# A change to a kernel

A Trainium2 kernel in Tile. Each change is traced through the code before it is run; then its result is given, and at the end why.

## The inputs

The reference program's inputs, by name, type and shape:

~~~text
x: float32 [64, 1024, 14, 14]
L0_conv_w1: float32 [256, 1024, 1, 1]
L0_conv_b1: float32 [256]
L0_conv_g1: float32 [256]
L0_conv_be1: float32 [256]
L0_conv_w2: float32 [256, 256, 3, 3]
L0_conv_b2: float32 [256]
L0_conv_g2: float32 [256]
L0_conv_be2: float32 [256]
L0_conv_w3: float32 [1024, 256, 1, 1]
L0_conv_b3: float32 [1024]
L0_conv_g3: float32 [1024]
L0_conv_be3: float32 [1024]
L0_conv_residual_scale: float32 [1]
L1_conv_w1: float32 [256, 1024, 1, 1]
L1_conv_b1: float32 [256]
L1_conv_g1: float32 [256]
L1_conv_be1: float32 [256]
L1_conv_w2: float32 [256, 256, 3, 3]
L1_conv_b2: float32 [256]
L1_conv_g2: float32 [256]
L1_conv_be2: float32 [256]
L1_conv_w3: float32 [1024, 256, 1, 1]
L1_conv_b3: float32 [1024]
L1_conv_g3: float32 [1024]
L1_conv_be3: float32 [1024]
L1_conv_residual_scale: float32 [1]
~~~

## The kernel

This version passes the check below. Parts that the changes do not touch are left out, as marked.

~~~python
import itertools
from contextlib import ExitStack
from functools import partial
import concourse.bass as bass
import concourse.tile as tile
from concourse import masks, mybir
from concourse._compat import with_exitstack
FP = mybir.dt.float32
AF = mybir.ActivationFunctionType
ALU = mybir.AluOpType
P = 128
N, C, H, W = 64, 1024, 14, 14
HW = H * W
M = 256
CS = C // P
MS = M // P
G = 2
T = N // G
PX = G * HW
WH = W // 2
EPS = 1e-5
NPX = N * HW
CH = 2
NT = NPX // (CH * P)
NZT = 4
LAG = 14
GI = 8
NG = N // GI
GPX = GI * HW
RT, NF, NK = 4, 6, 5
LINE = GI * W
BUFS = dict(u=3, t=3, r=4, sums=4, ms=3, f=2)
D0, D1D2, D3, D1, D2 = range(NK)
B1, G1, BE1, B2, G2, BE2 = (MS * i for i in range(6))
B3, G3, BE3 = (6 * MS + CS * i for i in range(3))
RS = 6 * MS + 3 * CS
NPAR = RS + 1
NROW = M
@with_exitstack
def bottlenecks(ctx: ExitStack, tc: tile.TileContext, x, w1s, w2s, w3s, pars, out):
    nc = tc.nc
    keep = ctx.enter_context(tc.tile_pool(name="keep", bufs=1))
    small = ctx.enter_context(tc.tile_pool(name="small", bufs=2))
    dram = ctx.enter_context(tc.tile_pool(name="dram", bufs=1, space=bass.MemoryType.DRAM))
    y_all = keep.tile([P, MS, NPX], FP, tag="y", name="y")
    y_grp = y_all.rearrange("p s (g h l) -> p s g h l", g=NG, h=H)
    mids = [dram.tile([P, CS * PX], FP, tag=f"mid{t}", name=f"mid{t}") for t in range(T)]
    us = [
        [dram.tile([P, MS, MS, NK, P], FP, tag=f"u{b}_{i}", name=f"u{b}_{i}") for i in range(NF)] for b in range(2)
    ]
    def two(t, s):
        j = t % (GI // G)
        return y_grp[:, s, t // (GI // G), :, j * G * W : (j + 1) * G * W]
    class Psum:
        def __init__(self, scope, cycle, **bufs):
            self.pool = scope.enter_context(tc.tile_pool(name="psum", bufs=1, space=bass.MemoryType.PSUM))
            self.cycle, self.bufs = itertools.cycle(cycle), bufs
        def tile(self, n=PX, tag=None):
            tag = tag or next(self.cycle)
            return self.pool.tile([P, 512], FP, tag=tag, name=tag, bufs=self.bufs.get(tag, 1))[:, :n]
    def load_x(pool, b, t, parts=1):
        xt = pool.tile([P, CS, PX], FP, tag="x", name=f"x_{b}_{t}")
        n = CS // parts
        for i in range(parts):
            nc.sync.dma_start(
                out=xt[:, i * n : (i + 1) * n, :].rearrange("p s f -> p (s f)"),
                in_=(x[t] if b == 0 else mids[t])[:, i * n * PX : (i + 1) * n * PX],
            )
        return xt
    def load_w1(pool, b):
        w = pool.tile([P, MS, 2, CS // 2, P], FP, tag="w1", name=f"w1_{b}")
        for h in range(2):
            for o in range(MS):
                nc.scalar.dma_start(out=w[:, o, h], in_=w1s[b][:, o, h])
        return w
    def combine(pool, name, a):
        s = [pool.tile(a[0][0].shape, FP, tag=f"{name}s{i}", name=f"{name}s{i}") for i in range(4)]
        tc.keep_in_program_order(nc.vector.tensor_add(s[0], a[1][0], a[1][1]))
        nc.vector.tensor_sub(s[1], s[0], a[0][0])
        tc.keep_in_program_order(nc.vector.tensor_sub(s[2], a[0][0], a[1][0]))
        nc.vector.tensor_sub(s[3], a[0][1], s[1])
        return a, s
    def combine_w1(pool, w):
        return combine(pool, "w1", [[w[:, o, h] for h in range(2)] for o in range(MS)])
    def combine_w3(pool, w):
        n = CS // 2
        return combine(pool, "w3", [[w[:, s, o * n : (o + 1) * n] for s in range(MS)] for o in range(2)])
    def load_w3(pool, b):
        w = pool.tile([P, MS, CS, P], FP, tag="w3", name=f"w3_{b}")
        nc.sync.dma_start(out=w, in_=w3s[b])
        return w
    def matmul(*args, **kw):
        tc.keep_in_program_order(nc.tensor.matmul(*args, **kw))
    def filters(b, s, o, spare):
        first, second = spare
        w = 3 * P
        g = first[:, : 3 * w].rearrange("p (r m) -> p r m", r=3)
        even, quad = first[:, 3 * w : 4 * w], first[:, 4 * w : 5 * w]
        nc.sync.dma_start(out=g, in_=w2s[b][:, s, o])
        tc.keep_in_program_order(nc.vector.tensor_add(even, g[:, 0], g[:, 2]))
        nc.scalar.activation(even, even, AF.Copy, scale=-1.0 / 6)
        tc.keep_in_program_order(
            nc.vector.scalar_tensor_tensor(quad, g[:, 2], 4.0, g[:, 0], ALU.mult, ALU.add)
        )
        nc.scalar.activation(quad, quad, AF.Copy, scale=1.0 / 24)
        n = NK * P
        for i in range(NF):
            u = second[:, (i - 1) * n : i * n] if 0 < i < NF - 1 else first[:, 3 * w :][:, (2 * w if i == 0 else 0) :]
            u = u[:, :n].rearrange("p (k m) -> p k m", k=NK)
            r = u[:, 0:3, :].rearrange("p k m -> p (k m)")
            if i in (0, NF - 1):
                nc.scalar.activation(r, g[:, 0 if i == 0 else 2], AF.Copy, scale=0.25 if i == 0 else 1.0)
            else:
                base, by = ((even, -1.0 / 6), (even, 1.0 / 6), (quad, 1.0 / 12), (quad, -1.0 / 12))[i - 1]
                nc.vector.scalar_tensor_tensor(r, g[:, 1], by, base, ALU.mult, ALU.add)
            nc.vector.tensor_sub(
                u[:, D1 : D2 + 1], u[:, D0 : D3 + 1 : D3 - D0], u[:, D1D2 : D1D2 + 1].to_broadcast([P, 2, P])
            )
            nc.gpsimd.dma_start(out=us[b][i][:, s, o], in_=u)
    class Seven:
        def bank(self, tag):
            return self.psum.tile(self.n, self.prefix + tag)
        def p1(self):
            self.y = self.bank("y")
            yield from self.product(self.y, self.a[0][0], self.b[0][0], True)
            self.after1()
        def p2(self):
            self.x = self.bank("x")
            yield from self.product(self.x, self.a[0][1], self.b[1][0], True)
            self.after2()
        def p3(self):
            yield from self.product(self.p, self.s[3], self.b[1][1], False)
            self.after3()
        def p4(self):
            yield from self.product(self.y, self.a[1][1], self.t4, False)
            self.after4()
        def p5(self):
            self.p = self.bank("p")
            yield from self.product(self.p, self.s[0], self.t1, True)
            self.after5()
        def p6(self):
            yield from self.product(self.y, self.s[1], self.t2, False)
            self.after6()
        def p7(self):
            yield from self.product(self.y, self.s[2], self.t3, False)
            self.after7()
    def stream(items):
        before = None
# ... lines 149 to 163 left out
    def act(*args, **kw):
        tc.keep_in_program_order(nc.scalar.activation(*args, **kw))
    class Conv1(Seven):
        prefix = "a"
        def __init__(self, psum, pool, xs, ts, w1, par, stats):
            self.psum, self.pool, self.ts, self.par, self.stats = psum, pool, ts, par, stats
            self.a, self.s = w1
            self.n = n = len(xs) * PX // 2
            px = [slice(0, n)] * 2 if len(xs) == 2 else [slice(0, n), slice(n, 2 * n)]
            self.b = [
                [xt[:, h * CS // 2 : (h + 1) * CS // 2, p] for xt, p in zip((xs[0], xs[-1]), px)] for h in range(2)
            ]
        def sum(self, i):
            return self.pool.tile([P, CS // 2, self.n], FP, tag=f"at{i}", name=f"at{i}")
        def product(self, bank, w, b, start):
            n = CS // 2
            for i in range(n):
                matmul(bank, w[:, i, :], b[:, i, :], start=start and i == 0, stop=i == n - 1, skip_group_check=True)
                yield
        def saved(self, tag):
            v = self.pool.tile([P, self.n], FP, tag=tag, name=tag)
            act(v, self.y, AF.Copy)
            return v
        def end(self):
            if self.ts[-1] == T - 1 - len(self.ts):
                summarize(self.stats, T // 2 - 1, T - len(self.ts), PX)
        def result(self, o, i, bank, more=None):
            bias = self.par[:, B1 + o : B1 + o + 1]
            if len(self.ts) == 2:
# ... lines 193 to 203 left out
        def after1(self):
            self.u1 = self.saved("au1")
            self.t1, self.t2, self.t3 = (self.sum(i) for i in range(1, 4))
            nc.vector.tensor_sub(self.t3, self.b[1][1], self.b[0][1])
            nc.vector.tensor_add(self.t2, self.t3, self.b[0][0])
            nc.vector.tensor_sub(self.t1, self.b[0][1], self.b[0][0])
        def after2(self):
            self.result(0, 0, self.x, self.u1)
        def after3(self):
            self.result(0, 1, self.p, self.u2)
        def after4(self):
            self.result(1, 0, self.y)
        def after5(self):
            pass
        def after6(self):
            self.u2 = self.saved("au2")
            self.t4 = self.sum(4)
            nc.vector.tensor_sub(self.t4, self.b[1][0], self.t2)
        def after7(self):
            self.result(1, 1, self.p, self.saved("au3"))
    class Conv3(Seven):
        prefix = "c"
        def __init__(self, psum, pool, xt, q, ys, sums, w3, aff, to):
            self.psum, self.pool, self.xt, self.n = psum, pool, xt, PX // 2
            self.o, self.to = (q, q + CS // 2), to
            (a, s), (self.scale, self.shift) = w3, aff
            self.a, self.s = [[w[:, q] for w in row] for row in a], [w[:, q] for w in s]
            self.b, (self.t1, self.t2, self.t3, self.t4) = ys, sums
            self.u12 = pool.tile([P, PX], FP, tag="cu12", name="cu12", bufs=2)
        def product(self, bank, w, b, start):
            matmul(
                bank.rearrange("p (h l) -> p h l", l=G * W), w, b, start=start, stop=True, skip_group_check=True
            )
            yield
        def saved(self, v, row):
            o = self.o[row]
            act(v, self.y, AF.Identity, scale=self.scale[:, o : o + 1])
            return v
        def part(self, row, i):
            return self.xt[:, self.o[row], i * self.n : (i + 1) * self.n]
        def add(self, row, i, bank):
            o, v = self.o[row], self.part(row, i)
            nc.vector.scalar_tensor_tensor(v, bank, self.scale[:, o : o + 1], v, ALU.mult, ALU.add)
        def relu(self, row):
            o = self.o[row]
            v = self.xt[:, o, :]
            act(v, v, AF.Relu, bias=self.shift[:, o : o + 1])
        def after1(self):
            self.saved(self.u12[:, : self.n], 0)
        def after6(self):
            self.saved(self.u12[:, self.n :], 0)
        def after2(self):
            self.add(0, 0, self.x)
        def after5(self):
            self.add(1, 1, self.p)
        def after7(self):
            u3 = self.saved(self.pool.tile([P, self.n], FP, tag="cu3", name="cu3", bufs=2), 1)
            nc.gpsimd.tensor_add(self.part(1, 1), self.part(1, 1), u3)
        def after3(self):
            self.add(0, 1, self.p)
            v = self.xt[:, self.o[0], :]
            nc.gpsimd.tensor_add(v, v, self.u12)
        def after4(self):
            self.add(1, 0, self.y)
        def end(self):
            for row in range(2):
                self.relu(row)
            if self.to is not None:
                nc.scalar.dma_start(out=self.to, in_=self.xt.rearrange("p s f -> p (s f)"))
    def plain_conv1(psum, t, xt, a, par, stats):
        banks = [psum.tile() for o in range(MS)]
        for h in range(2):
            for o, ps in enumerate(banks):
                for s in range(CS // 2):
                    matmul(ps, a[o][h][:, s], xt[:, h * CS // 2 + s], start=h + s == 0, stop=h + s == CS // 2)
        for o, ps in enumerate(banks):
            y = two(t, o)
            nc.scalar.activation(
                y, ps.rearrange("p (h l) -> p h l", h=H), AF.Identity, bias=par[:, B1 + o : B1 + o + 1]
            )
            nc.vector.bn_stats(stats[:, o, t, :], y)
    def norm(s, y, aff):
        scale, shift = aff
        nc.scalar.activation(y, y, AF.Relu, bias=shift[:, s : s + 1], scale=scale[:, s : s + 1])
    def norm_vector(s, y, aff):
        scale, shift = aff
        nc.vector.tensor_scalar(y, y, scale[:, s : s + 1], shift[:, s : s + 1], ALU.mult, ALU.add)
        nc.vector.tensor_scalar(y, y, 0.0, None, ALU.max)
    def conv2(psum, pool, b, par, aff, stats):
        pairs = [(g, p) for g in range(NG) for p in ((1, 2), (3, 4), (0, NF - 1))]
        def rows(g, s, k, first, end):
            return y_grp[:, s, g, 4 * first + k - 1 : 4 * end + k - 4 : 4, :]
        def new(tag):
            return pool.tile([P, MS, RT, LINE], FP, tag=tag, name=tag, bufs=BUFS.get(tag, 1))
        def last(to, g, k, by, s=slice(0, MS)):
            nc.scalar.activation(to[:, s, RT - 1, :], y_grp[:, s, g, 4 * (RT - 1) + k - 1, :], AF.Copy, scale=by)
        def stt(to, a, by, c):
            nc.vector.scalar_tensor_tensor(to, a, by, c, ALU.mult, ALU.add)
        def combine(g, pair, between=None):
            full = RT - 1
            ra, rb = new("r"), new("r")
            made = []
            def ready(r):
                i = pair[len(made)]
                lines = (full if i == NF - 1 else RT) * GI
                r = r.rearrange("p s r (i w) -> p s (r i) w", i=GI)[:, :, :lines]
                sums = pool.tile([P, MS, RT * GI, WH], FP, tag="sums", name="sums", bufs=BUFS["sums"])[:, :, :lines]
                nc.vector.tensor_add(sums, r[:, :, :, WH:], r[:, :, :, :WH])
                u = pool.tile([P, MS, MS, NK, P], FP, tag="u", name="u", bufs=BUFS["u"])
                nc.sync.dma_start(out=u, in_=us[b][i])
                made.append((i, lines, r, sums, u))
            both = slice(0, MS)
            if pair[0] == 1:
                t1, t2 = new("t"), new("t")
                slots = [both] if between is None else [slice(s, s + 1) for s in range(MS)]
                for part in slots:
                    if part.start:
                        between()
                    last(t1, g, 2, -4.0, part)
                    last(t2, g, 1, -4.0, part)
                    for s in range(part.start, part.stop):
                        stt(t1[:, s, :full], rows(g, s, 2, 0, full), -4.0, rows(g, s, 4, 0, full))
                        stt(t2[:, s, :full], rows(g, s, 1, 0, full), -4.0, rows(g, s, 3, 0, full))
                    nc.vector.tensor_add(ra[:, part], t1[:, part], t2[:, part])
                ready(ra)
                nc.vector.tensor_sub(rb, t1, t2)
                ready(rb)
            elif pair[0] == 3:
                t3, t4 = new("t"), new("t")
                last(t3, g, 2, -1.0)
                last(t4, g, 1, -1.0)
                for t, k in ((t3, 4), (t4, 3)):
                    ins = nc.vector.tensor_sub(
                        t[:, :, :full], rows(g, both, k, 0, full), rows(g, both, k - 2, 0, full)
                    )
                    if g == 0:
                        tc.keep_in_program_order(ins)
                stt(ra, t4, 2.0, t3)
                ready(ra)
                stt(rb, t4, -2.0, t3)
                ready(rb)
            else:
                last(ra, g, 2, -5.0)
                for s in range(MS):
                    stt(ra[:, s, :full], rows(g, s, 2, 0, full), -5.0, rows(g, s, 4, 0, full))
                    stt(rb[:, s, :full], rows(g, s, 3, 0, full), -5.0, rows(g, s, 5, 0, full))
                for s in range(MS):
                    stt(ra[:, s, 1:], rows(g, s, 0, 1, RT), 4.0, ra[:, s, 1:])
                    stt(rb[:, s, :full], rows(g, s, 1, 0, full), 4.0, rb[:, s, :full])
                ready(ra)
                ready(rb)
            return made
        def products(made, first):
            done = []
            for i, lines, r, sums, u in made:
                n = lines * WH
                m = psum.tile(2 * RT * GI * WH).rearrange("p (o n) -> p o n", o=MS)
                eos = [psum.tile(2 * RT * GI * WH).rearrange("p (q n) -> p q n", q=2) for o in range(MS)]
                def shared(o, s):
                    nc.tensor.matmul(
                        m[:, o, :n], u[:, s, o, D1D2], sums[:, s].rearrange("p l c -> p (l c)"),
                        start=(s == 0), stop=(s == MS - 1),
                    )
                def columns(o, s, part):
                    odd, even = (eos[o][:, q, :n].rearrange("p (l c) -> p l c", c=WH) for q in range(2))
                    to, k, v = (
                        (odd, D1, r[:, s, :, WH:]),
                        (odd[:, :, : WH - 1], D3, r[:, s, :, WH + 1 :]),
                        (even, D2, r[:, s, :, :WH]),
                        (even[:, :, 1:], D0, r[:, s, :, : WH - 1]),
                    )[part]
                    start = s == 0 and part % 2 == 0
                    stop = s == MS - 1 and part % 2 == 1
                    if by_slot:
                        start, stop = s + part == 0, s == MS - 1 and part == 3
                    nc.tensor.matmul(to, u[:, s, o, k], v, start=start, stop=stop, skip_group_check=by_slot)
                by_slot = first and not done
                if by_slot:
                    order = [(s, o, part) for s in range(MS) for o in range(MS) for part in range(4)]
                    order += [(s, o, None) for o in range(MS) for s in range(MS)]
                else:
                    order = [
                        (s, o, part) for o in range(MS) for part in (None, 0, 1, 2, 3) for s in range(MS)
                    ]
                for s, o, part in order:
                    if part is None:
                        shared(o, s)
                    else:
                        columns(o, s, part)
                ms = pool.tile([P, MS, RT * GI * WH], FP, tag="ms", name="ms", bufs=BUFS["ms"])
                if i == 1:
                    for o in range(MS):
                        nc.scalar.activation(
                            ms[:, o, :n], m[:, o, :n], AF.Identity, bias=par[:, B2 + o : B2 + o + 1]
                        )
                else:
                    nc.scalar.activation(ms[:, :, :n], m[:, :, :n], AF.Copy)
                done.append((n, lines, ms, eos))
            return done
        def column(item, f, o):
            n, lines, ms, eos = item
            nc.vector.tensor_tensor(
                f[:, o].rearrange("p r (i q c) -> p q (r i) c", i=GI, q=2)[:, :, :lines],
                eos[o][:, :, :n].rearrange("p q (l c) -> p q l c", c=WH),
                ms[:, o, None, :n].to_broadcast([P, 2, n]).rearrange("p q (l c) -> p q l c", c=WH),
                ALU.add,
            )
        def finish(g, pair, done, acc):
            fa, fb = new("f"), new("f")
            out_rows = [y_grp[:, :, g, k::4, :] for k in range(4)]
            full = RT - 1
            def stat(o, k):
                nc.vector.bn_stats(stats[:, o, 4 * g + k, :], out_rows[k][:, o])
            if pair[0] in (1, 3):
                for item, f in zip(done, (fa, fb)):
                    for o in range(MS):
                        column(item, f, o)
            if pair[0] == 1:
                acc = new("fa"), new("fb")
                nc.vector.tensor_add(acc[0], fa, fb)
                nc.vector.tensor_sub(acc[1], fa, fb)
            elif pair[0] == 3:
                a, d = acc
                c, e = new("fc"), new("fd")
                nc.vector.tensor_add(c, fa, fb)
                nc.vector.tensor_sub(e, fa, fb)
                for o in range(MS):
                    stt(out_rows[1][:, o], e[:, o], 2.0, d[:, o])
                    stt(out_rows[2][:, o], c[:, o, :full], 4.0, a[:, o, :full])
                nc.vector.tensor_add(a, a, c)
                stt(d[:, :, :full], e[:, :, :full], 8.0, d[:, :, :full])
                for o in range(MS):
                    stat(o, 1)
                    stat(o, 2)
            else:
                for item, f, more, k in zip(done, (fa, fb), acc, (0, 3)):
                    n = RT if k == 0 else full
                    for o in range(MS):
                        column(item, f, o)
                        nc.vector.tensor_add(out_rows[k][:, o], more[:, o, :n], f[:, o, :n])
                        stat(o, k)
                if g == NG - 2:
                    summarize(stats, 4 * (NG // 2), 4 * (NG - 1), GPX // 4)
            return acc
        half = 8
        norm(0, y_grp[:, 0, 0], aff)
        norm_vector(1, y_grp[:, 1, 0, :half], aff)
        ahead = combine(*pairs[0], lambda: norm(1, y_grp[:, 1, 0, half:], aff))
        acc = None
        for k, (g, pair) in enumerate(pairs):
            if pair[0] == 1 and g + 1 < NG:
                for s in range(MS):
                    norm(s, y_grp[:, s, g + 1], aff)
            now, ahead = ahead, combine(*pairs[k + 1]) if k + 1 < len(pairs) else None
            acc = finish(g, pair, products(now, k == 0), acc)
    def conv3(psum, t, o, w3):
        ps = psum.tile()
        for s in range(MS):
            matmul(
                ps.rearrange("p (h l) -> p h l", h=H), w3[:, s, o, :], two(t, s), start=(s == 0), stop=(s == MS - 1)
            )
        return ps
    def gram(psum, pool, aff, crow, beside):
        g0, g1 = psum.tile(M + 1, "cp"), psum.tile(P + 1, "ap")
        zts = [pool.tile([P, CH, M + 1], FP, tag=f"zt{i}", name=f"zt{i}") for i in range(NZT)]
# ... lines 469 to 471 left out
        def products(k, zt):
            for c in range(CH):
                first, last = k == 0 and c == 0, k == NT - 1 and c == CH - 1
                nc.tensor.matmul(g0, zt[:, c, 0:P], zt[:, c, :], start=first, stop=last)
                nc.tensor.matmul(g1, zt[:, c, P:M], zt[:, c, P:], start=first, stop=last)
        before = None
        for k in range(NT):
# ... lines 479 to 486 left out
            tp = psum.tile(CH * M)
# ... lines 488 to 503 left out
    def conv3_stats(psum, one, pool, grams, w3, ccol, mv):
        g0p, g1p = grams
        g0 = one.tile([P, M + 1], FP, tag="g0", name="g0")
        g1 = one.tile([P, P + 1], FP, tag="g1", name="g1")
        off = one.tile([P, P], FP, tag="goff", name="goff")
        nc.vector.tensor_scalar(g0, g0p, 1.0 / NPX, None, ALU.mult)
        nc.scalar.activation(g1, g1p, AF.Copy, scale=1.0 / NPX)
        nc.vector.tensor_scalar(off, g0[:, P:M], 2.0, None, ALU.mult)
        m = one.tile([P, MS, 2], FP, tag="zmean", name="zmean")
# ... lines 513 to 515 left out
        quad = psum.tile(3 * CS, "ax").rearrange("p (o k) -> p o k", k=3)
        ones = one.tile([P, 1], FP, tag="ones", name="ones")
        nc.vector.memset(ones, 1.0)
        half = CS // 2
        q = pool.tile([P, MS, C], FP, tag="x", name="q")
        for h in range(2):
            cols = slice(h * half, (h + 1) * half)
            t0, t1 = psum.tile(half * P), psum.tile(half * P)
# ... lines 524 to 535 left out
        r = small.tile([P, CS, 3], FP, tag="quad", name="quad")
        nc.vector.tensor_copy(r, quad)
        nc.vector.tensor_copy(mv[:, :, 0], r[:, :, 0])
        sq = small.tile([P, CS], FP, tag="sq", name="sq")
        nc.vector.tensor_mul(sq, r[:, :, 1], r[:, :, 1])
        nc.vector.tensor_sub(mv[:, :, 1], r[:, :, 2], sq)
    def residual(psum, pool, b, t, w3, aff, made=()):
        scale, shift = aff
        xt = load_x(pool, b, t)
        to = mids[t] if b == 0 else out[t]
# ... lines 546 to 558 left out
    def fused(psum, pool, xpool, first, w1, w3, aff, par, stats):
        xs = [first, load_x(xpool, 0, 1)]
        def last_convs():
            for t in range(1, T):
# ... lines 563 to 566 left out
                for i in range(4):
                    v = pool.tile([P, PX // 2], FP, tag=f"ct{i}", name=f"ct{i}", bufs=2 if i > 1 else 1)
# ... lines 569 to 576 left out
        def first_convs():
            for t in range(T):
                yield Conv1(psum, pool, xs[t : t + 1], (t,), w1, par, stats)
# ... lines 580 to 586 left out
    def stats_tile(n, name):
        return keep.tile([P, n, T, nc.vector.BN_STATS_DIM], FP, tag=f"stats{n}", name=name)
    def summarize(stats, half, end, count):
        n = stats.shape[1]
        mv = small.tile([P, n, 2, nc.vector.BN_AGGR_DIM], FP, tag=f"part{n}", name="part")
        bounds = 0, half, end
        for o in range(n):
            for h in range(2):
                nc.vector.bn_aggr(
                    mv[:, o, h, :], stats[:, o, bounds[h] : bounds[h + 1], :].rearrange("p t f -> p (t f)")
                )
        for h in range(2):
            to, c = stats[:, :, end - 1, 3 * h : 3 * h + 3], float(count * (bounds[h + 1] - bounds[h]))
            nc.vector.memset(to[:, :, 0:1], c)
            nc.vector.tensor_copy(to[:, :, 1:2], mv[:, :, h, 0:1])
            nc.vector.tensor_scalar(to[:, :, 2:3], mv[:, :, h, 1:2], c, None, ALU.mult)
    def aggregate(stats, first):
        n = stats.shape[1]
        mv = small.tile([P, n, nc.vector.BN_AGGR_DIM], FP, tag=f"mv{n}", name="mv")
        for o in range(n):
            nc.vector.bn_aggr(mv[:, o, :], stats[:, o, first:, :].rearrange("p t f -> p (t f)"))
        return mv
    def affine(mv, n, par, g, be, conv_bias=None):
        def tl(name):
            return small.tile([P, n], FP, tag=f"{name}{n}", name=name)
        v, sd, r, q = tl("v"), tl("sd"), tl("r"), tl("q")
        nc.scalar.activation(sd, mv[:, :, 1], AF.Sqrt, bias=eps)
        nc.vector.tensor_scalar(v, mv[:, :, 1], EPS, None, ALU.add)
        nc.vector.reciprocal(r, sd)
        nc.vector.tensor_mul(q, r, v)
        nc.vector.scalar_tensor_tensor(q, q, -0.5, r, ALU.mult, ALU.mult)
        nc.vector.scalar_tensor_tensor(r, q, 1.5, r, ALU.add, ALU.mult)
        scale, shift = tl("scale"), tl("shift")
        nc.vector.tensor_mul(scale, r, par[:, g : g + n])
        if conv_bias is None:
            off = mv[:, :, 0]
        else:
            off = tl("off")
            bias = par[:, conv_bias : conv_bias + n]
            nc.vector.tensor_add(off, mv[:, :, 0], bias)
            nc.vector.tensor_sub(off, off, bias)
        nc.vector.scalar_tensor_tensor(shift, off, -1.0, scale, ALU.mult, ALU.mult)
        nc.vector.tensor_add(shift, shift, par[:, be : be + n])
        return scale, shift
    def softplus(par):
        a = par[:, RS : RS + 1]
        def tl(name):
            return small.tile([P, 1], FP, tag=name, name=name)
# ... lines 635 to 651 left out
    ident = keep.tile([P, P], FP, tag="ident", name="ident")
    eps = keep.tile([P, 1], FP, tag="eps", name="eps")
# ... lines 654 to 656 left out
    with tc.tile_pool(name="first", bufs=1) as one, tc.tile_pool(
        name="first_x", bufs=4
    ) as xpool, ExitStack() as scope:
        psum = Psum(scope, ["ps"], ps=4, ay=2)
        w1 = load_w1(one, 0)
        pair = [load_x(xpool, 0, t, 4 if t == 0 else 2) for t in range(2)]
        for b in range(2):
            p = keep.tile([P, NPAR], FP, tag=f"par{b}", name=f"par{b}")
# ... lines 665 to 670 left out
        def items():
            for t in range(2, T, 2):
                xs = [load_x(xpool, 0, t + i) for i in range(2)]
                yield Conv1(psum, one, xs, (t, t + 1), w1, par[0], stats1)
                if t % 4 == 2 and t // 4 < MS * MS:
                    piece = t // 4
                    spare = y_all[:, piece % MS, NPX // 2 :].rearrange("p (i f) -> i p f", i=2)
                    filters(0, piece // MS, piece % MS, spare)
        for _ in stream(items()):
            pass
    for b in range(2):
        pb = par[b]
        sp = softplus(pb)
        ccol = keep.tile([P, MS], FP, tag="ccol", name="ccol")
        nc.vector.tensor_scalar(ccol, pb[:, BE2 : BE2 + MS], 0.0, None, ALU.max)
        aff = affine(aggregate(stats1, T - 3 + b), MS, pb, G1, BE1)
        stats2 = stats_tile(MS, f"stats2_{b}")
        with tc.tile_pool(name=f"conv2_{b}", bufs=1) as pool, ExitStack() as scope:
            conv2(Psum(scope, ["ps"], ps=8), pool, b, pb, aff, stats2)
        with tc.tile_pool(name=f"last_{b}", bufs=1) as one, tc.tile_pool(
            name=f"last_x_{b}", bufs=4 if b == 0 else 5
        ) as xpool:
            w3 = load_w3(one, b)
            if b == 0:
                w1 = load_w1(one, b + 1)
            aff = affine(aggregate(stats2, 4 * (NG - 1) - 1), MS, pb, G2, BE2)
            with ExitStack() as scope:
                if b == 0:
                    psum = Psum(scope, ["cy", "ay", "cx", "cy", "ay"], cy=2, ay=2)
                else:
                    psum = Psum(scope, ["ps"], ps=5)
                with tc.tile_pool(name=f"gram_{b}", bufs=1) as pool:
                    crow = pool.tile([P, M], FP, tag="crow", name="crow")
                    nc.sync.dma_start(out=crow, in_=pars[b][:, NPAR:])
                    tc.keep_in_program_order(nc.vector.tensor_scalar(crow, crow, 0.0, None, ALU.max))
                    def piece(s, o):
                        spare = [xpool.tile([P, CS * PX], FP, tag="x", name="spare") for i in range(2)]
                        filters(1, s, o, spare)
# ... lines 709 to 715 left out
                    mv3 = small.tile([P, CS, nc.vector.BN_AGGR_DIM], FP, tag="mv3", name="mv3")
# ... lines 717 to 726 left out
                with tc.tile_pool(name=f"conv1_{b + 1}", bufs=1) as pool:
                    fused(psum, pool, xpool, first, *weights, aff, par[b + 1], stats1)
def kernel(**inputs):
# ... lines 730 to 732 left out
    def packed(b):
        def get(name):
            return np.asarray(inputs[f"L{b}_conv_{name}"])
        cols = [get(n).reshape(P, MS) for n in ("b1", "g1", "be1", "b2", "g2", "be2")]
# ... lines 737 to 749 left out
    aps = {
        k: nc.dram_tensor(k, v.shape, mybir.dt.from_np(v.dtype), kind="ExternalInput").ap()
        for k, v in arrays.items()
    }
    out = nc.dram_tensor("out", (T, P, CS * PX), FP, kind="ExternalOutput").ap()
# ... lines 755 to 762 left out
~~~

## The check

Each version is built for the chip and then run in the instruction-level simulator with its race detector on. The run must end, and the outputs must be finite and agree with the reference within bounds. A version can fail by a data race, a semaphore race, a deadlock, NaN or inf, wrong values, a read of memory that it has not written, or a refusal by the build. The simulator fills memory that was never written with NaN and refuses most reads of bytes that still belong to an earlier tile. Tile gives a tile its slot at its first write; tiles of one tag take their slots in the order in which the code first writes them, while other ready work may be reordered; a deadlock over slots is found when the kernel is built.

## Change 1, to the kernel above

~~~diff
--- before.py
+++ after.py
@@ -27,10 +27,15 @@
 GI = 8
 NG = N // GI
 GPX = GI * HW
-RT, NF, NK = 4, 6, 5
+RT, NF = 4, 6
 LINE = GI * W
-BUFS = dict(u=3, t=3, r=4, sums=4, ms=3, f=2)
-D0, D1D2, D3, D1, D2 = range(NK)
+BUFS = dict(u=3, t=3, r=4, sums=4, diffs=2, v=2, ms=3, f=2)
+PARTS = 5
+FOUR = 3, 4, 5
+NKS = [4 if i in FOUR else 5 for i in range(NF)]
+NK = max(NKS)
+D0, D1D2, D3, D1, D2 = range(5)
+D0M2, SUM, DIFF, D3M1 = range(4)
 B1, G1, BE1, B2, G2, BE2 = (MS * i for i in range(6))
 B3, G3, BE3 = (6 * MS + CS * i for i in range(3))
 RS = 6 * MS + 3 * CS
@@ -46,7 +51,8 @@
     y_grp = y_all.rearrange("p s (g h l) -> p s g h l", g=NG, h=H)
     mids = [dram.tile([P, CS * PX], FP, tag=f"mid{t}", name=f"mid{t}") for t in range(T)]
     us = [
-        [dram.tile([P, MS, MS, NK, P], FP, tag=f"u{b}_{i}", name=f"u{b}_{i}") for i in range(NF)] for b in range(2)
+        [dram.tile([P, MS, MS, NKS[i], P], FP, tag=f"u{b}_{i}", name=f"u{b}_{i}") for i in range(NF)]
+        for b in range(2)
     ]
     def two(t, s):
         j = t % (GI // G)
@@ -104,18 +110,32 @@
         )
         nc.scalar.activation(quad, quad, AF.Copy, scale=1.0 / 24)
         n = NK * P
+        rest = first[:, 5 * w + n :]
+        bases = {1: (even, -1.0 / 6), 2: (even, 1.0 / 6), 3: (quad, 1.0 / 12), 4: (quad, -1.0 / 12)}
         for i in range(NF):
-            u = second[:, (i - 1) * n : i * n] if 0 < i < NF - 1 else first[:, 3 * w :][:, (2 * w if i == 0 else 0) :]
-            u = u[:, :n].rearrange("p (k m) -> p k m", k=NK)
-            r = u[:, 0:3, :].rearrange("p k m -> p (k m)")
-            if i in (0, NF - 1):
-                nc.scalar.activation(r, g[:, 0 if i == 0 else 2], AF.Copy, scale=0.25 if i == 0 else 1.0)
+            u = second[:, (i - 1) * n :] if i in bases else first[:, 3 * w :][:, (2 * w if i == 0 else 0) :]
+            u = u[:, : NKS[i] * P].rearrange("p (k m) -> p k m", k=NKS[i])
+            row, by = g[:, 0 if i == 0 else 2], 0.25 if i == 0 else 1.0
+            if i in bases:
+                base, by = bases[i]
+                row = rest[:, :w] if i in FOUR else u[:, 0:3, :].rearrange("p k m -> p (k m)")
+                nc.vector.scalar_tensor_tensor(row, g[:, 1], by, base, ALU.mult, ALU.add)
+                by = 1.0
+            if i in FOUR:
+                r0, r1, r2 = (row[:, k * P : (k + 1) * P] for k in range(3))
+                ends = rest[:, w : w + P]
+                nc.vector.tensor_add(ends, r0, r2)
+                nc.vector.tensor_add(u[:, SUM], ends, r1)
+                nc.vector.tensor_sub(u[:, DIFF], ends, r1)
+                nc.scalar.activation(u[:, SUM : DIFF + 1], u[:, SUM : DIFF + 1], AF.Copy, scale=0.5 * by)
+                nc.scalar.activation(u[:, D0M2], r0, AF.Copy, scale=-by)
+                nc.scalar.activation(u[:, D3M1], r2, AF.Copy, scale=by)
             else:
-                base, by = ((even, -1.0 / 6), (even, 1.0 / 6), (quad, 1.0 / 12), (quad, -1.0 / 12))[i - 1]
-                nc.vector.scalar_tensor_tensor(r, g[:, 1], by, base, ALU.mult, ALU.add)
-            nc.vector.tensor_sub(
-                u[:, D1 : D2 + 1], u[:, D0 : D3 + 1 : D3 - D0], u[:, D1D2 : D1D2 + 1].to_broadcast([P, 2, P])
-            )
+                if i not in bases:
+                    nc.scalar.activation(u[:, 0:3, :].rearrange("p k m -> p (k m)"), row, AF.Copy, scale=by)
+                nc.vector.tensor_sub(
+                    u[:, D1 : D2 + 1], u[:, D0 : D3 + 1 : D3 - D0], u[:, D1D2 : D1D2 + 1].to_broadcast([P, 2, P])
+                )
             nc.gpsimd.dma_start(out=us[b][i][:, s, o], in_=u)
     class Seven:
         def bank(self, tag):
@@ -290,7 +310,12 @@
         nc.vector.tensor_scalar(y, y, scale[:, s : s + 1], shift[:, s : s + 1], ALU.mult, ALU.add)
         nc.vector.tensor_scalar(y, y, 0.0, None, ALU.max)
     def conv2(psum, pool, b, par, aff, stats):
-        pairs = [(g, p) for g in range(NG) for p in ((1, 2), (3, 4), (0, NF - 1))]
+        pairs = [(g, p) for g in range(NG) for p in ((1, 2), (3, 4), (NF - 1, 0))]
+        full = RT - 1
+        moments = small.tile([P, MS, 2, NG - 2], FP, tag="moments", name="moments")
+        center = small.tile([P, MS], FP, tag="center", name="center")
+        first_stats = pool.tile([P, MS, PARTS, nc.vector.BN_STATS_DIM], FP, tag="first_stats", name="first_stats")
+        idle = pool.tile([P, GPX], FP, tag="idle", name="idle")
         def rows(g, s, k, first, end):
             return y_grp[:, s, g, 4 * first + k - 1 : 4 * end + k - 4 : 4, :]
         def new(tag):
@@ -300,18 +325,33 @@
         def stt(to, a, by, c):
             nc.vector.scalar_tensor_tensor(to, a, by, c, ALU.mult, ALU.add)
         def combine(g, pair, between=None):
-            full = RT - 1
             ra, rb = new("r"), new("r")
             made = []
-            def ready(r):
-                i = pair[len(made)]
-                lines = (full if i == NF - 1 else RT) * GI
+            def ready(i, r):
+                lines = (full if i in (3, 4) else RT) * GI
                 r = r.rearrange("p s r (i w) -> p s (r i) w", i=GI)[:, :, :lines]
-                sums = pool.tile([P, MS, RT * GI, WH], FP, tag="sums", name="sums", bufs=BUFS["sums"])[:, :, :lines]
+                def half(tag):
+                    v = pool.tile([P, MS, RT * GI, WH], FP, tag=tag, name=tag, bufs=BUFS[tag])
+                    return v[:, :, :lines]
+                sums, diffs = half("sums"), None
                 nc.vector.tensor_add(sums, r[:, :, :, WH:], r[:, :, :, :WH])
-                u = pool.tile([P, MS, MS, NK, P], FP, tag="u", name="u", bufs=BUFS["u"])
+                if i in FOUR:
+                    diffs = half("diffs")
+                    nc.vector.tensor_sub(diffs, r[:, :, :, :WH], r[:, :, :, WH:])
+                    v = pool.tile([P, MS, RT * GI, W], FP, tag="v", name="v", bufs=BUFS["v"])[:, :, :lines]
+                    for s in range(MS):
+                        q = r[:, s].rearrange("p l (q c) -> p l q c", q=2)
+                        nc.vector.tensor_sub(
+                            v[:, s, :, 1 : W - 1].rearrange("p l (q c) -> p l q c", q=2),
+                            q[:, :, :, 1:], q[:, :, :, : WH - 1],
+                        )
+                    nc.scalar.activation(v[:, :, :, 0], r[:, :, :, 0], AF.Copy)
+                    nc.scalar.activation(v[:, :, :, W - 1], r[:, :, :, W - 1], AF.Copy, scale=-1.0)
+                    r = v
+                u = pool.tile([P, MS * MS * NK * P], FP, tag="u", name="u", bufs=BUFS["u"])
+                u = u[:, : MS * MS * NKS[i] * P].rearrange("p (s o k m) -> p s o k m", s=MS, o=MS, m=P)
                 nc.sync.dma_start(out=u, in_=us[b][i])
-                made.append((i, lines, r, sums, u))
+                made.append((i, lines, r, sums, diffs, u))
             both = slice(0, MS)
             if pair[0] == 1:
                 t1, t2 = new("t"), new("t")
@@ -319,53 +359,59 @@
                 for part in slots:
                     if part.start:
                         between()
-                    last(t1, g, 2, -4.0, part)
-                    last(t2, g, 1, -4.0, part)
+                    last(t1, g, 2, -3.0, part)
+                    last(t2, g, 1, -3.0, part)
                     for s in range(part.start, part.stop):
                         stt(t1[:, s, :full], rows(g, s, 2, 0, full), -4.0, rows(g, s, 4, 0, full))
                         stt(t2[:, s, :full], rows(g, s, 1, 0, full), -4.0, rows(g, s, 3, 0, full))
                     nc.vector.tensor_add(ra[:, part], t1[:, part], t2[:, part])
-                ready(ra)
+                ready(1, ra)
                 nc.vector.tensor_sub(rb, t1, t2)
-                ready(rb)
+                ready(2, rb)
             elif pair[0] == 3:
-                t3, t4 = new("t"), new("t")
-                last(t3, g, 2, -1.0)
-                last(t4, g, 1, -1.0)
+                t3, t4 = (new("t")[:, :, :full] for i in range(2))
                 for t, k in ((t3, 4), (t4, 3)):
-                    ins = nc.vector.tensor_sub(
-                        t[:, :, :full], rows(g, both, k, 0, full), rows(g, both, k - 2, 0, full)
-                    )
+                    ins = nc.vector.tensor_sub(t, rows(g, both, k, 0, full), rows(g, both, k - 2, 0, full))
                     if g == 0:
                         tc.keep_in_program_order(ins)
-                stt(ra, t4, 2.0, t3)
-                ready(ra)
-                stt(rb, t4, -2.0, t3)
-                ready(rb)
+                stt(ra[:, :, :full], t4, 2.0, t3)
+                ready(3, ra)
+                stt(rb[:, :, :full], t4, -2.0, t3)
+                ready(4, rb)
             else:
-                last(ra, g, 2, -5.0)
+                last(ra, g, 2, -4.0)
+                last(rb, g, 1, -1.0)
                 for s in range(MS):
+                    stt(rb[:, s, :full], rows(g, s, 3, 0, full), -5.0, rows(g, s, 5, 0, full))
                     stt(ra[:, s, :full], rows(g, s, 2, 0, full), -5.0, rows(g, s, 4, 0, full))
-                    stt(rb[:, s, :full], rows(g, s, 3, 0, full), -5.0, rows(g, s, 5, 0, full))
+                for s in range(MS):
+                    stt(rb[:, s, :full], rows(g, s, 1, 0, full), 4.0, rb[:, s, :full])
+                ready(NF - 1, rb)
                 for s in range(MS):
                     stt(ra[:, s, 1:], rows(g, s, 0, 1, RT), 4.0, ra[:, s, 1:])
-                    stt(rb[:, s, :full], rows(g, s, 1, 0, full), 4.0, rb[:, s, :full])
-                ready(ra)
-                ready(rb)
+                ready(0, ra)
             return made
         def products(made, first):
             done = []
-            for i, lines, r, sums, u in made:
+            for i, lines, r, sums, diffs, u in made:
                 n = lines * WH
-                m = psum.tile(2 * RT * GI * WH).rearrange("p (o n) -> p o n", o=MS)
-                eos = [psum.tile(2 * RT * GI * WH).rearrange("p (q n) -> p q n", q=2) for o in range(MS)]
-                def shared(o, s):
+                four = i in FOUR
+                def bank():
+                    return psum.tile(2 * RT * GI * WH).rearrange("p (o n) -> p o n", o=MS)
+                less = bank() if four else None
+                m = bank()
+                eos = [bank() for o in range(MS)]
+                def shared(to, k, v, o, s):
                     nc.tensor.matmul(
-                        m[:, o, :n], u[:, s, o, D1D2], sums[:, s].rearrange("p l c -> p (l c)"),
+                        to[:, o, :n], u[:, s, o, k], v[:, s].rearrange("p l c -> p (l c)"),
                         start=(s == 0), stop=(s == MS - 1),
                     )
                 def columns(o, s, part):
                     odd, even = (eos[o][:, q, :n].rearrange("p (l c) -> p l c", c=WH) for q in range(2))
+                    if four:
+                        to, k, v = ((odd, D3M1, r[:, s, :, WH:]), (even, D0M2, r[:, s, :, :WH]))[part]
+                        nc.tensor.matmul(to, u[:, s, o, k], v, start=(s == 0), stop=(s == MS - 1))
+                        return
                     to, k, v = (
                         (odd, D1, r[:, s, :, WH:]),
                         (odd[:, :, : WH - 1], D3, r[:, s, :, WH + 1 :]),
@@ -378,18 +424,28 @@
                         start, stop = s + part == 0, s == MS - 1 and part == 3
                     nc.tensor.matmul(to, u[:, s, o, k], v, start=start, stop=stop, skip_group_check=by_slot)
                 by_slot = first and not done
-                if by_slot:
-                    order = [(s, o, part) for s in range(MS) for o in range(MS) for part in range(4)]
-                    order += [(s, o, None) for o in range(MS) for s in range(MS)]
+                each = list(itertools.product(range(MS), range(MS)))
+                if four:
+                    for to, k, v in ((less, DIFF, diffs), (m, SUM, sums)):
+                        for o, s in each:
+                            shared(to, k, v, o, s)
+                    for o in range(MS):
+                        for part in range(2):
+                            for s in range(MS):
+                                columns(o, s, part)
+                elif by_slot:
+                    for s, o in each:
+                        for part in range(4):
+                            columns(o, s, part)
+                    for o, s in each:
+                        shared(m, D1D2, sums, o, s)
                 else:
-                    order = [
-                        (s, o, part) for o in range(MS) for part in (None, 0, 1, 2, 3) for s in range(MS)
-                    ]
-                for s, o, part in order:
-                    if part is None:
-                        shared(o, s)
-                    else:
-                        columns(o, s, part)
+                    for o in range(MS):
+                        for s in range(MS):
+                            shared(m, D1D2, sums, o, s)
+                        for part in range(4):
+                            for s in range(MS):
+                                columns(o, s, part)
                 ms = pool.tile([P, MS, RT * GI * WH], FP, tag="ms", name="ms", bufs=BUFS["ms"])
                 if i == 1:
                     for o in range(MS):
@@ -397,25 +453,34 @@
                             ms[:, o, :n], m[:, o, :n], AF.Identity, bias=par[:, B2 + o : B2 + o + 1]
                         )
                 else:
-                    nc.scalar.activation(ms[:, :, :n], m[:, :, :n], AF.Copy)
-                done.append((n, lines, ms, eos))
+                    nc.scalar.activation(ms[:, :, :n], (less if four else m)[:, :, :n], AF.Copy)
+                done.append((four, lines, m, ms, eos))
             return done
+        def halves(f, lines):
+            return f.rearrange("p o r (i q c) -> p o q (r i) c", i=GI, q=2)[:, :, :, :lines]
+        def shared_part(item, f):
+            four, lines, m, ms, eos = item
+            if four:
+                a, l = (v[:, :, : lines * WH].rearrange("p o (l c) -> p o l c", c=WH) for v in (m, ms))
+                for q, op in enumerate((ALU.subtract, ALU.add)):
+                    nc.vector.tensor_tensor(halves(f, lines)[:, :, q], a, l, op)
         def column(item, f, o):
-            n, lines, ms, eos = item
-            nc.vector.tensor_tensor(
-                f[:, o].rearrange("p r (i q c) -> p q (r i) c", i=GI, q=2)[:, :, :lines],
-                eos[o][:, :, :n].rearrange("p q (l c) -> p q l c", c=WH),
-                ms[:, o, None, :n].to_broadcast([P, 2, n]).rearrange("p q (l c) -> p q l c", c=WH),
-                ALU.add,
-            )
+            four, lines, m, ms, eos = item
+            n = lines * WH
+            to = more = halves(f, lines)[:, o]
+            if not four:
+                more = ms[:, o, None, :n].to_broadcast([P, 2, n]).rearrange("p q (l c) -> p q l c", c=WH)
+            nc.vector.tensor_tensor(to, eos[o][:, :, :n].rearrange("p q (l c) -> p q l c", c=WH), more, ALU.add)
         def finish(g, pair, done, acc):
             fa, fb = new("f"), new("f")
             out_rows = [y_grp[:, :, g, k::4, :] for k in range(4)]
-            full = RT - 1
-            def stat(o, k):
-                nc.vector.bn_stats(stats[:, o, 4 * g + k, :], out_rows[k][:, o])
+            to = {0: first_stats, NG - 1: stats[:, :, 1:]}.get(g)
+            def stat(o, k, lines):
+                if to is not None:
+                    nc.vector.bn_stats(to[:, o, k, :], lines[:, o])
             if pair[0] in (1, 3):
                 for item, f in zip(done, (fa, fb)):
+                    shared_part(item, f)
                     for o in range(MS):
                         column(item, f, o)
             if pair[0] == 1:
@@ -423,28 +488,66 @@
                 nc.vector.tensor_add(acc[0], fa, fb)
                 nc.vector.tensor_sub(acc[1], fa, fb)
             elif pair[0] == 3:
-                a, d = acc
-                c, e = new("fc"), new("fd")
+                a, d = (v[:, :, :full] for v in acc)
+                fa, fb = (v[:, :, :full] for v in (fa, fb))
+                c, e = (new(tag)[:, :, :full] for tag in ("fc", "fd"))
                 nc.vector.tensor_add(c, fa, fb)
                 nc.vector.tensor_sub(e, fa, fb)
                 for o in range(MS):
-                    stt(out_rows[1][:, o], e[:, o], 2.0, d[:, o])
-                    stt(out_rows[2][:, o], c[:, o, :full], 4.0, a[:, o, :full])
+                    stt(out_rows[1][:, o, :full], e[:, o], 2.0, d[:, o])
+                    stt(out_rows[2][:, o], c[:, o], 4.0, a[:, o])
                 nc.vector.tensor_add(a, a, c)
-                stt(d[:, :, :full], e[:, :, :full], 8.0, d[:, :, :full])
+                stt(d, e, 8.0, d)
                 for o in range(MS):
-                    stat(o, 1)
-                    stat(o, 2)
+                    stat(o, 1, out_rows[1][:, :, :full])
+                    stat(o, 2, out_rows[2])
+                if g == NG - 1:
+                    merge()
             else:
-                for item, f, more, k in zip(done, (fa, fb), acc, (0, 3)):
-                    n = RT if k == 0 else full
-                    for o in range(MS):
-                        column(item, f, o)
-                        nc.vector.tensor_add(out_rows[k][:, o], more[:, o, :n], f[:, o, :n])
-                        stat(o, k)
-                if g == NG - 2:
-                    summarize(stats, 4 * (NG // 2), 4 * (NG - 1), GPX // 4)
+                a, d = acc
+                end = y_grp[:, :, g, H - 1]
+                shared_part(done[0], fa)
+                for o in range(MS):
+                    column(done[0], fa, o)
+                    nc.vector.tensor_add(out_rows[3][:, o], d[:, o, :full], fa[:, o, :full])
+                    stat(o, 3, out_rows[3])
+                nc.vector.tensor_add(end, d[:, :, full], fa[:, :, full])
+                for o in range(MS):
+                    stat(o, 4, end)
+                for o in range(MS):
+                    column(done[1], fb, o)
+                    nc.vector.tensor_add(out_rows[0][:, o], a[:, o], fb[:, o])
+                    stat(o, 0, out_rows[0])
+                if g == 0:
+                    begin()
             return acc
+        def entry(half, count, mean, var):
+            to = stats[:, :, 0, 3 * half : 3 * half + 3]
+            nc.vector.memset(to[:, :, 0], float(count))
+            nc.vector.tensor_copy(to[:, :, 1], mean)
+            nc.vector.tensor_scalar(to[:, :, 2], var, float(count), None, ALU.mult)
+        def begin():
+            mv = small.tile([P, MS, nc.vector.BN_AGGR_DIM], FP, tag="mv_first", name="mv_first")
+            for o in range(MS):
+                nc.vector.bn_aggr(mv[:, o, :], first_stats[:, o].rearrange("p t f -> p (t f)"))
+            nc.vector.tensor_scalar(center, mv[:, :, 0], -1.0, None, ALU.mult)
+            entry(0, GPX, mv[:, :, 0], mv[:, :, 1])
+        def moment(g, o, k):
+            nc.scalar.activation(
+                idle, y_all[:, o, g * GPX : (g + 1) * GPX], (AF.Identity, AF.Square)[k], bias=center[:, o : o + 1],
+                accum_out=moments[:, o, k, g - 1 : g],
+            )
+        def merge():
+            n = GPX * (NG - 2)
+            m = small.tile([P, MS, 2], FP, tag="m12", name="m12")
+            for o in range(MS):
+                nc.vector.tensor_reduce(m[:, o], moments[:, o], mybir.AxisListType.X, ALU.add)
+            nc.vector.tensor_scalar(m, m, 1.0 / n, None, ALU.mult)
+            var = small.tile([P, MS], FP, tag="m12var", name="m12var")
+            nc.vector.tensor_mul(var, m[:, :, 0], m[:, :, 0])
+            nc.vector.tensor_sub(var, m[:, :, 1], var)
+            nc.vector.tensor_sub(m[:, :, 0], m[:, :, 0], center)
+            entry(1, n, m[:, :, 0], var)
         half = 8
         norm(0, y_grp[:, 0, 0], aff)
         norm_vector(1, y_grp[:, 1, 0, :half], aff)
@@ -456,6 +559,9 @@
                     norm(s, y_grp[:, s, g + 1], aff)
             now, ahead = ahead, combine(*pairs[k + 1]) if k + 1 < len(pairs) else None
             acc = finish(g, pair, products(now, k == 0), acc)
+            if g > 1 and pair[0] in (1, 3):
+                for i in range(2):
+                    moment(g - 1, (1, 3).index(pair[0]), i)
     def conv3(psum, t, o, w3):
         ps = psum.tile()
         for s in range(MS):
@@ -684,7 +790,7 @@
         ccol = keep.tile([P, MS], FP, tag="ccol", name="ccol")
         nc.vector.tensor_scalar(ccol, pb[:, BE2 : BE2 + MS], 0.0, None, ALU.max)
         aff = affine(aggregate(stats1, T - 3 + b), MS, pb, G1, BE1)
-        stats2 = stats_tile(MS, f"stats2_{b}")
+        stats2 = keep.tile([P, MS, 1 + PARTS, nc.vector.BN_STATS_DIM], FP, tag="stats2", name=f"stats2_{b}")
         with tc.tile_pool(name=f"conv2_{b}", bufs=1) as pool, ExitStack() as scope:
             conv2(Psum(scope, ["ps"], ps=8), pool, b, pb, aff, stats2)
         with tc.tile_pool(name=f"last_{b}", bufs=1) as one, tc.tile_pool(
@@ -693,7 +799,7 @@
             w3 = load_w3(one, b)
             if b == 0:
                 w1 = load_w1(one, b + 1)
-            aff = affine(aggregate(stats2, 4 * (NG - 1) - 1), MS, pb, G2, BE2)
+            aff = affine(aggregate(stats2, 0), MS, pb, G2, BE2)
             with ExitStack() as scope:
                 if b == 0:
                     psum = Psum(scope, ["cy", "ay", "cx", "cy", "ay"], cy=2, ay=2)
~~~

### Trace

1. Hunks in order.
 - Constants: `NKS` = [5,5,5,4,4,4], `NK` = 5, `PARTS` = 5, new tags `diffs` and `v`.
 - `us` DRAM tiles take `NKS[i]` filters.
 - `filters`: scratch `rest`, four-product filters for i = 3, 4, 5.
 - `conv2` head: pair order (1,2), (3,4), (5,0); tiles `moments` [P,2,2,6], `center`, `first_stats`, `idle`.
 - `combine`: `ready(i, r)`, `diffs`, `v`, flat `u`, last row tile with other factors.
 - `products`: extra PSUM tile `less`, new orders.
 - `finish`: `halves`, `shared_part`, row 13 apart, `begin`, `merge`.
 - Helpers `entry`, `begin`, `moment`, `merge`.
 - Main loop: `moment(g - 1, ...)` after `finish`.
 - `stats2` has 6 entries, and `aggregate(stats2, 0)` reads them.

2. `filters` space. `first` and `second` hold 3136 elements each, w = 384, n = 640. `rest = first[:, 5 * w + n :]` starts at 2560 and has 576 elements; `row` takes 384 and `ends` 128, in all 512. i=0 uses 1920..2559; i=5 uses 1152..1663 over `even` and `quad`, whose last readers i=1..4 come earlier in the code. In `second` the last piece is 1920..2431. All fit, and Tile orders the reuses.

3. Do the four filters match the data? Let B be `r[:WH]` (odd pixels) and A `r[WH:]` (even pixels). The old code gives odd[c] = w0 A[c] + w1 B[c] + w2 A[c+1] and even[c] = w0 B[c-1] + w1 A[c] + w2 B[c]. New: `SUM` is (w0+w1+w2)/2 on A+B, `DIFF` is (w0-w1+w2)/2 on B-A, `D0M2` is -w0 and `D3M1` is w2. `v` columns 1..6 hold B[c]-B[c-1] and 7..12 hold A[c+1]-A[c]; column 0 is B[0], column 13 is -A[6]. Even = m + less - w0(B[c]-B[c-1]), and odd = m - less + w2(A[c+1]-A[c]). Expanding gives the old sums. `enumerate((ALU.subtract, ALU.add))` gives q=0 (odd) the subtraction, which matches.

4. The last row tile, with inputs d0, d1, d2 = rows 11, 12, 13 and zeros below. `last(t1, g, 2, -3.0, part)` and `last(t2, g, 1, -3.0, part)` give -3(d1+d2) and -3(d2-d1); with filters -1/6(g0±g1+g2) these are the halves of a two-output form. i=0: 4(d0-d2) times g0/4. i=5: -d1 times g2. Row 12 = sum + i0, row 13 = difference + i5. `nc.vector.tensor_add(end, d[:, :, full], fa[:, :, full])` with `end` at H-1 = 13 agrees. `stt(d, e, 8.0, d)` and `a` touch only the first three row tiles in pair 3, so row tile 3 survives.

5. Unwritten parts of `r`, `f`? For i=3,4, `lines` = 24 and `ra[:, :, :full]` is written, matching. For i=5, `lines` = 32: `last(rb, g, 1, -1.0)` fills row tile 3 before `ready(NF - 1, rb)`. `fa` and `fb` are cut to `[:, :, :full]` before `c`, `e`. Nothing unwritten is read there.

6. PSUM. A four takes `less`, `m` and two `eos`: pair (3,4) takes 4+4 = 8 tiles, the pool's 8 banks. Each tile is 448 fp32, within a bank. Pair (5,0) takes 7. `finish` of one pair releases them before the products of the next pair need them, so no cycle arises. Within each bank the groups run one after another, s=0 `start` and s=1 `stop`, on disjoint columns. The Trainium skill's PSUM page says `first_mm` clears bits and not data, so a completed neighbour in the bank stays intact. `shared_part` takes `m` from PSUM and `ms` from SBUF, one PSUM input, which is legal; `column` likewise.

7. SBUF sum per partition. `y` 100352. `conv2`: u 30720, t 10752, r 14336, sums 7168, diffs 3584, v 7168, ms 5376, f 7168, fa..fd 14336, idle 6272, first_stats 256, in all 107136. Together 207488 of about 212,800 bytes, leaving about 5,300. Visible `keep`: ident 512, eps 32, pars 320, statistics 1536, ccol 32 = 2432. Visible `small` with two buffers is about 1.75 KiB without `softplus`, which is partly left out. The total comes close but the printed part fits; the rest cannot be formed.

8. Overwriting of y. The loop calls `combine(*pairs[k + 1])` before `finish`, so pair (5,0) of a group has read its rows before pair 3 writes rows 1 and 2. Group g's rows 0, 3 and 13 are written last, at pair 5. `moment(g - 1, ...)` runs in group g, so its y rows are complete.

9. Statistics entries. Group 0 writes `first_stats` 0..4 for both o (k=1,2 in pair 3; 3,4,0 in pair 5), then `begin()` writes `center` and entry half 0. Group 7 writes `stats` 1..5. Groups 1..6 depend on `moments`. The first `moment` comes at g=2, after `begin`, so `center` is written. Slots g-1 with argument 1..6 give 0..5.

10. When is each column of `moments` written relative to `merge`? By hand:
 - g=2, pair 1: after `finish`, `moment(1, 0, 0)` and `moment(1, 0, 1)` write o=0, column 0. Pair 3: o=1, column 0.
 - g=4: column 2 likewise.
 - g=7, pair 1: o=0, column 5.
 - g=7, pair 3: first `acc = finish(...)`, in which `if g == NG - 1: merge()` stands in the `elif pair[0] == 3` branch. Only after its return come `moment(6, 1, 0)` and `moment(6, 1, 1)`.

11. `merge` issues `nc.vector.tensor_reduce(m[:, o], moments[:, o], mybir.AxisListType.X, ALU.add)` for o=0 and o=1. For o=1 it reads six columns, 0..5; column 5, both k, has no earlier write. Could the scheduler put the `accum_out` writes first? Tile takes dependencies from program order, so the later write is a write after read and must wait for the reduce. Could an older value cover the bytes? `moments` is a tag of its own in `small`, with no memset, and block 0 is the first user of its slot. The bytes are never-written memory, filled with NaN.

12. Where it goes: `m` for o=1 becomes NaN, then `var`, `entry(1, ...)`, `aggregate(stats2, 0)`, the affine, and all later activations of that half. Block 1 takes the second slot of `small` and repeats the fault.

13. Remaining places. `aggregate(stats2, 0)` reads 6 entries, all written. The sign of `center` is right: `m[:, :, 0] - center` adds the mean back. `moment` reads y on ScalarE while nothing else writes groups 1..6 in `conv2`. `idle` is a single buffer written in order by one engine.

14. Weighing. The algebra, bank count and slots hold; the SBUF sum is close but the printed part fits. The certain fault is the order of `merge` and the last two `moment` calls: on every schedule the reduce reads [o=1, k, column 5] before any write. Its NaN is the consequence, and the forecast names the read that comes first.

Verdict before the run: it reads memory that it has not written, or goes out of bounds (chance of passing: 4 in 100).

### Result

The version read memory that it had not written, or went out of bounds.

~~~text
RuntimeError: Attempt to read data for sbuf tensor moments_1258 (id: 170) accessed memory that's partially uninitialized
~~~

## Trying a fix

Steps 10 and 11 found this: `moments_1258` is the `moments` tile. It is only "partially" uninitialized, since 10 of the 12 values of o=1 precede `merge`. The repair must place `merge` after both `moment(6, 1, ...)` calls; group 7's last pair does, beside `begin`.

~~~diff
--- before.py
+++ after.py
@@ -502,6 +502,4 @@
                     stat(o, 1, out_rows[1][:, :, :full])
                     stat(o, 2, out_rows[2])
-                if g == NG - 1:
-                    merge()
             else:
                 a, d = acc
@@ -521,4 +519,6 @@
                 if g == 0:
                     begin()
+                if g == NG - 1:
+                    merge()
             return acc
         def entry(half, count, mean, var):
~~~

The loop issues `moment(6, 1, 0)` and `moment(6, 1, 1)` after pair 3 of group 7, and `merge` now comes in pair 5's `finish`, so the reduce reads six written columns for each o. It still precedes `aggregate(stats2, 0)`. No tile or byte is added. What remains is a fault the stop hid: the values of the centred variance, the last-row algebra, or block 1. The hand expansion supports all three, so a pass is likely. Chance of passing: 88 in 100.

The patched version passed the check.

The pass confirms that the reduce now finds all its columns written, and that the rest shows no race and no wrong value within the check; the patched version was not run on a chip. The sentence "The hand expansion supports all three" claims too much: steps 3 and 4 expand only the filters and the last row, step 13 checks only the sign of `center` for the variance, and block 1 rests on this run. It cures the fault and adds no order beyond what the data need. `merge` stands one pair later in the code; no part of the change is undone.

## Why change 1 failed

Tile takes dependencies from program order: a write that stands after a read of the same bytes waits for that read, so no schedule could have put the late `accum_out` writes first. Before the change, `stat` wrote the entries inside `finish`, and `summarize` stood there after the writes of all the entries that it read.

A chip would be harmed as well (not run): the same order holds there, and the sums for o=1 would take in two values left in SBUF.

The trace in hindsight. Steps 10 and 11 decided it, and the message bears them out.

Step 6 is false in "Within each bank the groups run one after another": in the first product (`by_slot`) the odd and even parts alternate inside a bank under one `start`. Step 13 is false in "nothing else writes groups 1..6 in `conv2`": `norm` and `finish` write them; the true fact is that nothing in `conv2` writes group g-1 after its pair (5, 0).

The SBUF doubt of step 7 is settled: the failing version built and ran. The patched version, alike elsewhere, settles the filter algebra, the row 13 form and the PSUM slots within the check. Step 12's NaN and its repeat in block 1 were not seen, since the failing run stopped at its first such read.

To carry over. When values are written by calls in a loop and merged inside a function which that loop calls, check that every write whose value the merge reads stands before the merge in the code; the writes of the final trip are the ones most easily left behind it.
